# Prologue of the graph-attention kernel: lags of the feature-row pipeline, completion semaphores of the row-0 repair, per-row factor and the first-pass gate

A Trainium2 kernel in raw Bass, reviewed for correctness before it was run.

## The reference

~~~python
import numpy as np
import jax
import jax.numpy as jnp
def _softmax(x, axis=-1):
    return jax.nn.softmax(x, axis=axis)
def _gelu(x):
    return jax.nn.gelu(x, approximate=True)
def _silu(x):
    return jax.nn.silu(x)
def _sigmoid(x):
    return jax.nn.sigmoid(x)
def _layernorm(x, axis=-1, eps=1e-5):
    m = jnp.mean(x, axis=axis, keepdims=True)
    v = jnp.var(x, axis=axis, keepdims=True)
    return (x - m) / jnp.sqrt(v + eps)
def _scatter_add(tgt, idx, src, axis=0):
    return tgt.at[idx].add(src)
def _segment_sum(src, seg, n):
    return jax.ops.segment_sum(src, seg, n)
kernel_name = 'mk_adj_preln_d1_adj_256_281715'
def setup_inputs(seed: int = 0):
    np.random.seed(seed)
    _w = jnp.asarray
    def _rec_inputs():
        import jax
        import jax.numpy as jnp
        _gk = jax.random.key(seed)
        x = -0.0005207 + 1.001 * jax.random.normal(jax.random.fold_in(_gk, 1), (8192, 256), jnp.float32)
        _a = jax.random.bernoulli(jax.random.fold_in(_gk, 2), 0.00195312, (8192, 8192))
        _a = jnp.logical_or(_a, jnp.eye(8192, dtype=bool))
        _af = _a.astype(jnp.float32)
        adj = _af
        return x, adj
    x, adj = _rec_inputs()
    def _L0_gnn_setup():
        import jax, jax.numpy as jnp
        import numpy as np
        N = 8192
        F = 256
        NEG_INF = -9000000000000000.0
        ALPHA = 0.2
        THRESH = 1e-06
        key = jax.random.key(seed)
        k1, k2, k3, k4 = jax.random.split(key, 4)
        x = jax.random.normal(k1, (N, F), jnp.float32)
        h0 = jax.random.normal(k2, (N, F), jnp.float32)
        limit = float(np.sqrt(6.0 / (2 * F + 1)) * 1.414)
        a = jax.random.uniform(k3, (2 * F, 1), jnp.float32, -limit, limit)
        temp = jnp.zeros((5,), jnp.float32)
        adj = jax.random.bernoulli(k4, 0.005, (N, N)).astype(jnp.float32)
        adj = jnp.maximum(adj, jnp.eye(N, dtype=jnp.float32))
        return {'x': x, 'h0': h0, 'a': a, 'temp': temp, 'adj': adj, 'l': 1}
    _L0_gnn_all = _L0_gnn_setup()
    _L0_gnn_in = {k: v for k, v in _L0_gnn_all.items() if k in ('h0', 'a', 'temp', )}
    del _L0_gnn_all
    return {
        "x": x,
        "adj": adj,
        "L0_gnn_h0": _L0_gnn_in["h0"],
        "L0_gnn_a": _L0_gnn_in["a"],
        "L0_gnn_temp": _L0_gnn_in["temp"],
    }
def reference(x, adj, L0_gnn_h0, L0_gnn_a, L0_gnn_temp):
    import jax
    import jax.numpy as jnp
    def _L0_gnn_ref(x, h0, a, temp, adj, l):
        import jax, jax.numpy as jnp
        import numpy as np
        N = 8192
        F = 256
        NEG_INF = -9000000000000000.0
        ALPHA = 0.2
        THRESH = 1e-06
        Fdim = x.shape[1]
        feat_1 = x @ a[:Fdim]
        feat_2 = x @ a[Fdim:]
        e = jax.nn.leaky_relu(feat_1 + feat_2.T, ALPHA)
        att = jnp.where(adj > 0, e, NEG_INF)
        U = jax.nn.softmax(att, axis=1)
        P = 0.5 * U
        prop_u = U @ x
        rowsum = jnp.sum(U * P, axis=1)
        coe = jax.nn.sigmoid(temp)
        xi = x * rowsum[:, None]
        feat_odd = prop_u - xi
        feat_even = x + prop_u - xi
        feat = coe[2] * feat_odd + (1.0 - coe[2]) * feat_even
        sgn = jnp.sign(feat)
        mod = jnp.abs(feat)
        mod = jnp.where(mod > THRESH, mod - THRESH, 0.0)
        feat = mod * sgn
        pu = U @ feat
        feat_odd2 = feat - coe[3] * pu
        feat_even2 = pu + feat_odd2 * rowsum[:, None]
        feat_odd2 = coe[0] * feat_odd2 + (1.0 - coe[0]) * h0
        out = coe[1] * feat_even2 + (1.0 - coe[1]) * feat_odd2
        return out
    h = jnp.maximum(_layernorm(x, axis=-1), 0.0)
    x = x + _L0_gnn_ref(h, L0_gnn_h0, L0_gnn_a, L0_gnn_temp, adj, 1)
    return x
_drawn_inputs = setup_inputs
def setup_inputs(seed=0):
    import zlib
    import numpy as np
    out = dict(_drawn_inputs(seed))
    spreads = {'L0_gnn_temp': (0.0, 0.8)}
    factors = {}
    for name, (base, spread) in spreads.items():
        noise = np.random.default_rng([zlib.crc32(name.encode()), seed]).standard_normal(out[name].shape)
        drawn = base * np.exp(spread * noise) if base else spread * noise
        out[name] = jnp.asarray(drawn.astype(out[name].dtype))
    for name, factor in factors.items():
        out[name] = (out[name] * factor).astype(out[name].dtype)
    return out
~~~

## The kernel before

This version failed with a semaphore race:

~~~text
SemaphoreRace: Activation (I-1384) waits for semaphore $122 row0_in >= 16, which can be met by Activation (I-1375) (incremented it to 16) and also by Activation (I-1381) (incremented it to 32): on hardware the wait may pass after either.
~~~

~~~python
import concourse.bass as bass
from concourse import mybir
from contextlib import ExitStack
def graph_attention_layer(nc, x, adj, h0, a, temp, out):
    F32, F16, BF16 = mybir.dt.float32, mybir.dt.float16, mybir.dt.bfloat16
    ALU = mybir.AluOpType
    ACT = mybir.ActivationFunctionType
    AX = mybir.AxisListType
    P = 128
    N, F = x.shape
    TILES = N // P
    GROUP = 1024
    GPT = N // GROUP
    QPG = GROUP // P
    BODY = 3
    STEPS = BODY * GPT
    TURNS = TILES // BODY
    END = TILES * GPT - (TURNS - 1) * STEPS
    V_SLOTS = 12
    GROUPS = TILES * GPT
    CHUNK = 2 * GROUP
    CPT = N // CHUNK
    ADJ_SLOTS = 4
    PAIR_SLOTS = 4
    XG = 8
    NXG = TILES // XG
    BLK = 4
    NBLK = TILES // BLK
    F2_LAG = 3
    HALF = TILES // 2
    ALPHA, EPS, THRESH = 0.2, 1e-5, 1e-6
    H_SCALE = 2.0 ** 11
    U_SCALE = 2.0 ** 15
    FEAT_SCALE = 2.0 ** 10
    HI_LAG = 2
    SPLIT_LAG = GPT + 3
    STORE_LAG = SPLIT_LAG + 4
    BY_SCALAR = (3,)
    E1_AT = 5
    SD_AT = 23
    MAX_LAG = 2
    EARLY = 2
    E2_AT = 6
    MM_LAG = 3
    hs_dram = nc.dram_tensor("hs_scratch", (TILES, P, F), F32, kind="Internal").ap()
    ut_dram = nc.dram_tensor("ut_scratch", (TILES * GPT, P, 2 * GROUP), F16, kind="Internal").ap()
    fh_dram = nc.dram_tensor("feat_pair_scratch", (TILES, P, 2 * F), F16, kind="Internal").ap()
    ft_dram = nc.dram_tensor("feat_scratch", (TILES, P, F + 1), F32, kind="Internal").ap()
    x_t = x.rearrange("(t p) f -> t p f", p=P)
    h0_t = h0.rearrange("(t p) f -> t p f", p=P)
    out_t = out.rearrange("(t p) f -> t p f", p=P)
    adj_t = adj.rearrange("(t p) (g c) -> t g p c", p=P, c=GROUP)
    ctx = ExitStack()
    with ctx:
        def sb(name, shape, dt=F32):
            return ctx.enter_context(nc.sbuf_tensor(name, shape, dt))
        def pb(name, shape):
            return ctx.enter_context(nc.psum_tensor(name, shape, F32))
        def sem(name):
            return ctx.enter_context(nc.semaphore(name))
        rows = sb("rows", [P, 2, N])
        row_b, row_q = rows[:, 0, :], rows[:, 1, :]
        work = sb("work", [P, V_SLOTS + ADJ_SLOTS, GROUP])
        adj_sb = work[:, V_SLOTS:V_SLOTS + ADJ_SLOTS, :]
        xpair = sb("xpair", [P, TILES, 2 * F], F16)
        pair = sb("pair", [P, PAIR_SLOTS, 2, GROUP], F16)
        junk = sb("junk", [P, CHUNK], BF16)
        pu = sb("pu", [P, F])
        hrow = sb("hrow", [P, F + 1])
        fpair = sb("fpair", [P, 2 * F], F16)
        ident = sb("ident", [P, P])
        neg_ident = sb("neg_ident", [P, P], F16)
        c_all = sb("c_all", [P, TILES])
        vs = sb("vs", [P, BODY, GPT])
        sq_part = sb("sq_part", [P, BODY, CPT])
        small = sb("small", [P, 40])
        vsum, wden = small[:, 0:1], small[:, 1:2]
        rnorm = [small[:, 32 + i:33 + i] for i in range(BODY)]
        rbias = [small[:, 35 + i:36 + i] for i in range(BODY)]
        two_sq, s_row = small[:, 6:8], small[:, 8:9]
        gmax, ngmax, ngmax_q, gmax_c = (small[:, 9 + i:10 + i] for i in range(4))
        sig = small[:, 13:18]
        c1, nc3, m2s, k0, k_a, k_i = (small[:, 18 + i:19 + i] for i in range(6))
        om1, om0 = small[:, 24:25], small[:, 25:26]
        sq_sum = small[:, 26:27]
        acol = small[:, 28:32]
        acc = [pb(f"acc{i}", [P, 2 * F]) for i in range(BODY)]
        ps_t = [pb(f"ps_t{i}", [P, GROUP]) for i in range(2)]
        ps_f1 = pb("ps_f1", [P, TILES])
        gmax_ps = acc[2][:, 0:1]
        xs = work[:, :, :].rearrange("p a (t f) -> p (a t) f", f=F)
        stats = row_b[:, 0:TILES * 6].rearrange("p (t s) -> p t s", s=6)
        mv = row_b[:, TILES * 6:TILES * 8].rearrange("p (t s) -> p t s", s=2)
        ve, rstd, ytmp, hsc, nbias = (row_b[:, TILES * (8 + i):TILES * (9 + i)] for i in range(5))
        gblk = pu[:, 0:NBLK]
        one = ident[0:1, 0:1]
        h_t = [pair[:, i, :, :].rearrange("p a c -> p (a c)").bitcast(F32) for i in range(2)]
        a2_wide = hrow[:, 0:F].rearrange("p (k m) -> p k m", m=P)
        fx = rows[:, :, :].rearrange("p a n -> p (a n)").bitcast(F16).rearrange("p (t f) -> p t f", f=2 * F)
        ut_sb = work[:, :, :].rearrange("p a n -> p (a n)").bitcast(F16).rearrange("p (s c) -> p s c", c=4 * GROUP)
        ep = pair[:, :, :, :].rearrange("p s a c -> p (s a c)").bitcast(F32)[:, 0:8 * (F + 4)].rearrange(
            "p (s k f) -> p s k f", s=2, f=F + 4)
        names = """res_done pool_waited scratch_out id_done acol_in temp_in stats_done aggr_done ve_done sd_done rstd_chain nb_done relu_done
            h_hi h_lo ht_ps ht_sb f2_ps f1_done f2_sb blk_max gm_ps row0_in gm_chain row_done c_done a2_done
            sig_e coef_chain t_done v_done den_chain r_done norm_done sq_done tr_done hi_done lo_v lo_s
            mm_done e1_done pu_done pool_chain feat_done hs_in mm2_done e3_done
            out_done out_chain""".split()
        S = {n: sem(n) for n in names}
        x_in = [sem(f"x_in{i}") for i in range(NXG)]
        adj_in = [sem(f"adj_in{i}") for i in range(ADJ_SLOTS)]
        ut_out = [sem(f"ut_out{i}") for i in range(PAIR_SLOTS)]
        PAIRS = TILES // 2
        UT_SLOTS = 8
        QPT = GPT // 2
        ut_in = [sem(f"ut_in{i}") for i in range(UT_SLOTS)]
        fx_in = [sem(f"fx_in{i}") for i in range(NXG)]
        ep_in = [sem(f"ep_in{i}") for i in range(2)]
        o_out = [sem(f"o_out{i}") for i in range(2)]
        HS_STORED = 16 * NXG
        def wait_lo(eng, u, m):
            t, g = BODY * u + m // GPT, m % GPT
            by_s = [i for i in range(g + 1) if i in BY_SCALAR]
            if g in BY_SCALAR:
                eng.wait_ge(S["lo_s"], len(BY_SCALAR) * t + len(by_s))
            else:
                eng.wait_ge(S["lo_v"], (GPT - len(BY_SCALAR)) * t + g + 1 - len(by_s))
        HS_STORED = 16 * NXG
        POOL_OPS = 10
        def turns(eng, step, lag):
            for k in range(STEPS):
                step(0, k, True)
            with eng.Fori(1, TURNS) as u:
                for k in range(STEPS):
                    step(u, k, False)
            for k in range(STEPS, END + lag):
                step(TURNS - 1, k, False)
        def exists(m, first):
            return (m >= 0 or not first) and m < END
        block = ctx.enter_context(nc.Block())
        @block.sync
        def _(sp):
            for g in range(NXG):
                sp.dma_start(xs[:, g * XG:(g + 1) * XG, :],
                             x_t[g * XG:(g + 1) * XG].rearrange("t p f -> p t f")).then_inc(x_in[g], 16)
            for g in range(NXG):
                sp.wait_ge(S["relu_done"], XG * (g + 1))
                sp.dma_start(hs_dram[g * XG:(g + 1) * XG].rearrange("t p f -> p t f"),
                             xs[:, g * XG:(g + 1) * XG, :]).then_inc(S["scratch_out"], 16)
            sp.wait_ge(S["scratch_out"], HS_STORED)
            sp.wait_ge(S["h_lo"], NBLK)
            sp.wait_ge(S["ht_ps"], NBLK)
            for g in range(ADJ_SLOTS):
                sp.dma_start(adj_sb[:, g, :], adj_t[0, g]).then_inc(adj_in[g], 16)
            def step(u, k, first):
                if k < END and not (first and k < ADJ_SLOTS):
                    sp.wait_ge(S["v_done"], STEPS * u + k - ADJ_SLOTS + 1)
                    sp.dma_start(adj_sb[:, k % ADJ_SLOTS, :], adj_t[BODY * u + k // GPT, k % GPT])\
                        .then_inc(adj_in[k % ADJ_SLOTS], 16)
                m = k - STORE_LAG
                if exists(m, first):
                    wait_lo(sp, u, m)
                    sp.dma_start(ut_dram[STEPS * u + m], pair[:, m % PAIR_SLOTS].rearrange("p a c -> p (a c)"))\
                        .then_inc(ut_out[m % PAIR_SLOTS], 16)
                m = k - 2 * GPT
                if exists(m, first) and k % GPT == 3:
                    t = BODY * u + m // GPT
                    sp.wait_ge(S["scratch_out"], HS_STORED + 32 * t)
                    sp.dma_start(hrow[:, 0:F], hs_dram[t]).then_inc(S["hs_in"], 16)
            turns(sp, step, 2 * GPT)
            def load_fx(g):
                if g == 0:
                    sp.wait_ge(S["t_done"], GROUPS // 2)
                sp.wait_ge(S["scratch_out"], HS_STORED + 32 * XG * (g + 1))
                sp.dma_start(fx[:, g * XG:(g + 1) * XG, :],
                             fh_dram[g * XG:(g + 1) * XG].rearrange("t p f -> p t f")).then_inc(fx_in[g], 16)
            def load_ut(v, q, first):
                if not first:
                    sp.wait_ge(S["mm2_done"], UT_SLOTS * v + q - UT_SLOTS + 1)
                sp.dma_start(ut_sb[:, q, :].rearrange("p (g c) -> p g c", g=2),
                             ut_dram[bass.ds(2 * GPT * v + 2 * q, 2)].rearrange("g p c -> p g c"))\
                    .then_inc(ut_in[q], 16)
            def load_ep(v, par, first):
                t = 2 * v + par
                if not first:
                    sp.wait_ge(S["out_done"], t - 1)
                for i, src in enumerate((x_t[t], h0_t[t])):
                    sp.dma_start(ep[:, par, i, 0:F], src).then_inc(ep_in[par], 16)
                sp.dma_start(ep[:, par, 2, 0:F + 1], ft_dram[t]).then_inc(ep_in[par], 16)
            def store_out(v, par):
                sp.wait_ge(S["out_done"], 2 * v + par + 1)
                sp.dma_start(out_t[2 * v + par], ep[:, par, 3, 0:F]).then_inc(o_out[par], 16)
            sp.wait_ge(S["tr_done"], GROUPS)
            sp.wait_ge(S["sq_done"], GROUPS // 2)
            for i in range(PAIR_SLOTS):
                sp.wait_ge(ut_out[i], 16 * GROUPS // PAIR_SLOTS)
            for q in range(QPT):
                load_fx(2 * q)
                if q < QPT - 1:
                    load_fx(2 * q + 1)
                load_ut(0, q, True)
            load_fx(NXG - 1)
            sp.wait_ge(S["mm_done"], GROUPS)
            load_ep(0, 0, True)
            for q in range(QPT, 2 * QPT):
                load_ut(0, q, True)
            load_ep(0, 1, True)
            with sp.Fori(1, PAIRS) as v:
                for par in range(2):
                    for q in range(QPT):
                        load_ut(v, par * QPT + q, False)
                    load_ep(v, par, False)
                    store_out(v - 1, par)
            for par in range(2):
                store_out(PAIRS - 1, par)
            for par in range(2):
                sp.wait_ge(o_out[par], 16 * PAIRS)
        @block.gpsimd
        def _(pool):
            pool.memset(ident[:, :], 0.0).then_inc(S["id_done"], 1)
            pool.wait_ge(S["id_done"], 1)
            pool.affine_select(out=ident[:, :], in_=ident[:, :], compare_op=ALU.not_equal, fill=1.0, base=0,
                               pattern=[[-1, P]], channel_multiplier=1).then_inc(S["id_done"], 1)
            pool.wait_ge(S["id_done"], 2)
            pool.tensor_scalar(neg_ident[:, :], ident[:, :], -1.0, None, ALU.mult).then_inc(S["id_done"], 1)
            for b in range(NBLK):
                ts = slice(b * BLK, (b + 1) * BLK)
                pool.wait_ge(S["h_hi"], b + 1)
                pool.tensor_tensor(xpair[:, ts, F:2 * F], xs[:, ts, :], xpair[:, ts, 0:F], ALU.subtract)\
                    .then_inc(S["h_lo"], 1)
            pool.wait_ge(S["coef_chain"], 7)
            def wait(semaphore, value):
                pool.wait_ge(semaphore, value)
                pool.sem_inc(S["pool_waited"], 1)
            def epilogue(t, par, first):
                def then(op, i):
                    op.then_inc(S["pool_chain"], 1)
                    wait(S["pool_chain"], POOL_OPS * t + i)
                wait(S["sq_done"], CPT * (t + 1))
                then(pool.tensor_tensor(two_sq, sq_part[:, par, 0:2], sq_part[:, par, 2:4], ALU.add), 1)
                then(pool.tensor_tensor(sq_sum, two_sq[:, 0:1], two_sq[:, 1:2], ALU.add), 2)
                wait(S["hs_in"], 16 * (t + 1))
                then(pool.tensor_scalar(hrow[:, F:F + 1], sq_sum, 0.5, None, ALU.mult), 3)
                then(pool.tensor_scalar(s_row, hrow[:, F:F + 1], -1.0 / H_SCALE, m2s, ALU.mult, ALU.add), 4)
                then(pool.tensor_scalar(hrow[:, 0:F], hrow[:, 0:F], s_row, None, ALU.mult), 5)
                wait(S["pu_done"], t + 1)
                then(pool.tensor_tensor(hrow[:, 0:F], hrow[:, 0:F], pu[:, :], ALU.add), 6)
                then(pool.tensor_scalar(pu[:, :], hrow[:, 0:F], THRESH, -THRESH, ALU.min, ALU.max), 7)
                then(pool.tensor_tensor(hrow[:, 0:F], hrow[:, 0:F], pu[:, :], ALU.subtract), 8)
                then(pool.tensor_scalar(pu[:, :], hrow[:, 0:F], FEAT_SCALE, None, ALU.mult), 9)
                if not first:
                    wait(S["scratch_out"], HS_STORED + 32 * t)
                then(pool.tensor_copy(fpair[:, 0:F], pu[:, :]), 10)
                pool.tensor_tensor(fpair[:, F:2 * F], pu[:, :], fpair[:, 0:F], ALU.subtract)\
                    .then_inc(S["feat_done"], 1)
            for t in range(BODY):
                epilogue(t, t, t == 0)
            with pool.Fori(1, TURNS) as u:
                for par in range(BODY):
                    epilogue(BODY * u + par, par, False)
            epilogue(TILES - 1, (TILES - 1) % BODY, False)
        @block.scalar
        def _(act):
            act.dma_start(acol, a.rearrange("(w p) o -> p (w o)", p=P), allow_slow_non_contiguous=True)\
                .then_inc(S["acol_in"], 16)
            act.dma_start(sig, temp.partition_broadcast(P)).then_inc(S["temp_in"], 16)
            act.wait_ge(S["ve_done"], 1)
            act.activation(rstd[:, 0:HALF], ve[:, 0:HALF], ACT.Sqrt).then_inc(S["sd_done"], 1)
            def f2_out(b):
                act.wait_ge(S["f2_ps"], b + 1)
                act.activation(row_q[:, b * BLK * P:(b + 1) * BLK * P], acc[b % 2][:, :], ACT.Copy,
                               scale=1.0 / H_SCALE).then_inc(S["f2_sb"], 1)
            def fix_row0(b0, b1):
                act.wait_ge(S["f1_done"], b1)
                act.wait_ge(S["blk_max"], b1)
                cs = slice(b0 * BLK * P, b1 * BLK * P)
                act.dma_start(row_q[0:1, cs], row_q[1:2, cs]).then_inc(S["row0_in"], 16)
            for b in range(NBLK + F2_LAG):
                if b < NBLK:
                    for t in range(b * BLK, (b + 1) * BLK):
                        if t % HALF == 0:
                            act.wait_ge(S["nb_done"], t // HALF + 1)
                        act.activation(xs[:, t, :], xs[:, t, :], ACT.Relu, bias=nbias[:, t:t + 1],
                                       scale=hsc[:, t:t + 1]).then_inc(S["relu_done"], 1)
                        if t == SD_AT:
                            act.wait_ge(S["ve_done"], 2)
                            act.activation(rstd[:, HALF:TILES], ve[:, HALF:TILES], ACT.Sqrt)\
                                .then_inc(S["sd_done"], 1)
                if b == NBLK:
                    act.wait_ge(S["temp_in"], 16)
                    act.activation(sig, sig, ACT.Exp, scale=-1.0).then_inc(S["sig_e"], 1)
                if b >= F2_LAG:
                    f2_out(b - F2_LAG)
                if b == NBLK + F2_LAG - 2:
                    fix_row0(0, NBLK * (CPT - 1) // CPT)
            act.wait_ge(S["gm_chain"], 4)
            fix_row0(NBLK * (CPT - 1) // CPT, NBLK)
            act.wait_ge(S["f2_sb"], NBLK)
            for c in range(CPT):
                cs = slice(c * CHUNK, (c + 1) * CHUNK)
                if c == 0:
                    act.wait_ge(S["row0_in"], 16)
                if c == CPT - 1:
                    act.wait_ge(S["row0_in"], 32)
                act.activation(row_b[:, cs], row_q[:, cs], ACT.Exp, bias=ngmax).then_inc(S["row_done"], 1)
                act.wait_ge(S["row_done"], 2 * c + 1)
                act.activation(row_q[:, cs], row_q[:, cs], ACT.Exp, bias=ngmax_q, scale=ALPHA)\
                    .then_inc(S["row_done"], 1)
                if c == 0:
                    act.activation(c_all[:, :], ps_f1[:, :], ACT.Exp, bias=gmax_c,
                                   scale=1.0 - ALPHA).then_inc(S["c_done"], 1)
            def high(u, k, first):
                act.wait_ge(S["tr_done"], STEPS * u + k + 1)
                if not (first and k < PAIR_SLOTS):
                    act.wait_ge(S["mm_done"], STEPS * u + k - PAIR_SLOTS + 1)
                    act.wait_ge(ut_out[k % PAIR_SLOTS],
                                16 * (STEPS // PAIR_SLOTS * u + k // PAIR_SLOTS))
                act.activation(pair[:, k % PAIR_SLOTS, 0, :], ps_t[k % 2][:, :], ACT.Copy).then_inc(S["hi_done"], 1)
            def step(u, k, first):
                par, ck = (k // GPT) % BODY, (k % GPT) // 2
                s0 = k // 2 * 2 % V_SLOTS
                chunk = work[:, s0:s0 + 2, :].rearrange("p a c -> p (a c)")
                t, c = BODY * u + k // GPT, STEPS // 2 * u + k // 2
                if k < END and k % 2 == 0:
                    if k % GPT == 0:
                        act.wait_ge(S["r_done"], t + 1)
                    act.activation(chunk, chunk, ACT.Identity, bias=rbias[par], scale=rnorm[par])\
                        .then_inc(S["norm_done"], 1)
                if k < END and k % 2 == 1:
                    act.wait_ge(S["norm_done"], c + 1)
                    if k % GPT == 1 and not (first and k < BODY * GPT):
                        act.wait_ge(S["pool_chain"], POOL_OPS * (t - BODY) + 1)
                    if not (first and k == 1):
                        act.wait_ge(S["sq_done"], c)
                    act.activation(junk[:, :], chunk, ACT.Square, scale=1.0 / U_SCALE,
                                   accum_out=sq_part[:, par, ck:ck + 1]).then_inc(S["sq_done"], 1)
                m = k - HI_LAG - 1
                if exists(m, first) and m % GPT in BY_SCALAR:
                    act.wait_ge(S["res_done"], len(BY_SCALAR) * (BODY * u + m // GPT) + BY_SCALAR.index(m % GPT) + 1)
                    act.activation(pair[:, m % PAIR_SLOTS, 1, :], ps_t[m % 2][:, :], ACT.Copy).then_inc(S["lo_s"], 1)
                m = k - HI_LAG
                if exists(m, first):
                    high(u, m, first)
                m = k - 2 * GPT
                if exists(m, first) and k % GPT == 0:
                    t = BODY * u + m // GPT
                    act.wait_ge(S["feat_done"], t + 1)
                    act.dma_start(fh_dram[t], fpair[:, :]).then_inc(S["scratch_out"], 16)
                    act.dma_start(ft_dram[t], hrow[:, :]).then_inc(S["scratch_out"], 16)
                m = k - GPT
                if exists(m, first) and k % GPT == E1_AT:
                    t = BODY * u + m // GPT
                    act.wait_ge(S["mm_done"], GPT * (t + 1))
                    if not (first and t == 0):
                        act.wait_ge(S["feat_done"], t)
                    act.activation(pu[:, :], acc[m // GPT % BODY][:, F:2 * F], ACT.Copy,
                                   scale=1.0 / (U_SCALE * H_SCALE)).then_inc(S["e1_done"], 1)
            turns(act, step, GPT + 1)
            def phase2(v, par):
                t = 2 * v + par
                act.wait_ge(S["mm2_done"], QPT * (t + 1))
                if not (isinstance(t, int) and t == 0):
                    act.wait_ge(S["out_done"], t)
                act.activation(pu[:, :], acc[par][:, F:2 * F], ACT.Copy,
                               scale=1.0 / (U_SCALE * FEAT_SCALE)).then_inc(S["e3_done"], 1)
            act.wait_ge(S["feat_done"], TILES)
            phase2(0, 0)
            phase2(0, 1)
            with act.Fori(1, PAIRS) as v:
                phase2(v, 0)
                phase2(v, 1)
        @block.vector
        def _(dve):
            dve.wait_ge(S["acol_in"], 16)
            for k in range(2):
                dve.tensor_copy(a2_wide[:, k, 1:P], acol[:, 2 + k:3 + k].to_broadcast([P, P - 1]))\
                    .then_inc(S["a2_done"], 1)
                dve.tensor_copy(a2_wide[:, k, 0:1], acol[:, k:k + 1]).then_inc(S["a2_done"], 1)
            def layernorm_stats(g):
                ts = range(g * XG, (g + 1) * XG)
                dve.wait_ge(x_in[g], 16)
                for t in ts:
                    dve.bn_stats(stats[:, t, :], xs[:, t, :]).then_inc(S["stats_done"], 1)
                dve.wait_ge(S["stats_done"], XG * (g + 1))
                for t in ts:
                    dve.bn_aggr(mv[:, t, :], stats[:, t, :]).then_inc(S["aggr_done"], 1)
            def layernorm_scales(half):
                ts = slice(half * HALF, (half + 1) * HALF)
                chain = S["rstd_chain"]
                def then(op, i):
                    op.then_inc(chain, 1)
                    dve.wait_ge(chain, 5 * half + i)
                dve.wait_ge(S["sd_done"], half + 1)
                then(dve.reciprocal(rstd[:, ts], rstd[:, ts]), 1)
                then(dve.tensor_tensor(ytmp[:, ts], rstd[:, ts], rstd[:, ts], ALU.mult), 2)
                then(dve.tensor_tensor(ytmp[:, ts], ytmp[:, ts], ve[:, ts], ALU.mult), 3)
                then(dve.tensor_scalar(ytmp[:, ts], ytmp[:, ts], -0.5 * H_SCALE, 1.5 * H_SCALE, ALU.mult, ALU.add), 4)
                then(dve.tensor_tensor(hsc[:, ts], rstd[:, ts], ytmp[:, ts], ALU.mult), 5)
                dve.scalar_tensor_tensor(nbias[:, ts], mv[:, ts, 0], -1.0, hsc[:, ts], ALU.mult, ALU.mult)\
                    .then_inc(S["nb_done"], 1)
            def variances(half):
                ts = slice(half * HALF, (half + 1) * HALF)
                dve.wait_ge(S["aggr_done"], HALF * (half + 1))
                dve.tensor_scalar(ve[:, ts], mv[:, ts, 1], EPS, None, ALU.add).then_inc(S["ve_done"], 1)
            def block_max(b):
                dve.wait_ge(S["f2_sb"], b + 1)
                dve.reduce_max(gblk[:, b:b + 1], row_q[:, b * BLK * P:(b + 1) * BLK * P], AX.X)\
                    .then_inc(S["blk_max"], 1)
            def h_block(b):
                dve.wait_ge(S["ht_ps"], b + 1)
                if b >= 2:
                    dve.wait_ge(S["f2_ps"], b - 1)
                dve.tensor_copy(h_t[b % 2], ps_t[b % 2][:, :]).then_inc(S["ht_sb"], 1)
                dve.tensor_copy(xpair[:, b * BLK:(b + 1) * BLK, 0:F], xs[:, b * BLK:(b + 1) * BLK, :])\
                    .then_inc(S["h_hi"], 1)
                if b >= MAX_LAG:
                    block_max(b - MAX_LAG)
            for g in range(NXG // 2):
                layernorm_stats(g)
            variances(0)
            layernorm_scales(0)
            for b in range(EARLY):
                for g in range(NXG // 2 * b // EARLY, NXG // 2 * (b + 1) // EARLY):
                    layernorm_stats(NXG // 2 + g)
                h_block(b)
            variances(1)
            layernorm_scales(1)
            for b in range(EARLY, NBLK):
                h_block(b)
            done = [0]
            def then(name, op):
                done[0] += 1
                op.then_inc(S[name], 1)
                dve.wait_ge(S[name], done[0])
            dve.wait_ge(S["sig_e"], 1)
            then("coef_chain", dve.tensor_scalar(sig, sig, 1.0, None, ALU.add))
            then("coef_chain", dve.reciprocal(sig, sig))
            then("coef_chain", dve.tensor_scalar(m2s, sig[:, 2:3], -1.0 / H_SCALE, 1.0 / H_SCALE, ALU.mult, ALU.add))
            then("coef_chain", dve.tensor_scalar(nc3, sig[:, 3:4], -1.0, None, ALU.mult))
            then("coef_chain", dve.tensor_copy(c1, sig[:, 1:2]))
            then("coef_chain", dve.tensor_scalar(om1, sig[:, 1:2], -1.0, 1.0, ALU.mult, ALU.add))
            then("coef_chain", dve.tensor_scalar(om0, sig[:, 0:1], -1.0, 1.0, ALU.mult, ALU.add))
            then("coef_chain", dve.tensor_tensor(k0, om1, om0, ALU.mult))
            then("coef_chain", dve.tensor_tensor(k_a, om1, sig[:, 0:1], ALU.mult))
            for b in range(NBLK - MAX_LAG, NBLK):
                block_max(b)
            dve.wait_ge(S["blk_max"], NBLK)
            done[0] = 0
            then("gm_chain", dve.reduce_max(gmax, gblk, AX.X))
            dve.wait_ge(S["gm_ps"], 1)
            then("gm_chain", dve.tensor_scalar(ngmax, gmax_ps, -1.0, None, ALU.mult))
            then("gm_chain", dve.tensor_scalar(ngmax_q, gmax_ps, -ALPHA, None, ALU.mult))
            then("gm_chain", dve.tensor_scalar(gmax_c, gmax_ps, 1.0 - ALPHA, None, ALU.mult))
            dve.wait_ge(S["c_done"], 1)
            dve.wait_ge(S["scratch_out"], 16 * NXG)
            def step(u, k, first):
                par, g = (k // GPT) % BODY, k % GPT
                t = BODY * u + k // GPT
                slot = k % V_SLOTS
                if k < END and k % 2 == 0:
                    cs = slice(g * GROUP, g * GROUP + CHUNK)
                    if first and k < GPT:
                        dve.wait_ge(S["row_done"], g + 2)
                    if not (first and k < V_SLOTS):
                        dve.wait_ge(S["tr_done"], STEPS * u + k - V_SLOTS + 2)
                        dve.wait_ge(S["sq_done"], STEPS // 2 * u + (k - V_SLOTS) // 2 + 1)
                    dve.scalar_tensor_tensor(work[:, slot:slot + 2, :].rearrange("p a c -> p (a c)"), row_b[:, cs],
                                             c_all[:, bass.ds(t, 1)], row_q[:, cs], ALU.mult, ALU.max)\
                        .then_inc(S["t_done"], 1)
                    dve.wait_ge(S["t_done"], STEPS // 2 * u + k // 2 + 1)
                if k < END:
                    dve.wait_ge(adj_in[k % ADJ_SLOTS], 16 * (STEPS // ADJ_SLOTS * u + k // ADJ_SLOTS + 1))
                    dve.scalar_tensor_tensor(work[:, slot, :], adj_sb[:, k % ADJ_SLOTS, :], 0.0, work[:, slot, :],
                                             ALU.is_gt, ALU.mult, accum_out=vs[:, par, g:g + 1])\
                        .then_inc(S["v_done"], 1)
                if k < END and g == GPT - 1:
                    chain = S["den_chain"]
                    dve.wait_ge(S["v_done"], STEPS * u + k + 1)
                    dve.reduce_sum(vsum, vs[:, par, :], AX.X).then_inc(chain, 1)
                    dve.wait_ge(chain, 3 * t + 1)
                    dve.tensor_scalar(rbias[par], vsum, 0.0, U_SCALE / N, ALU.is_equal, ALU.mult).then_inc(chain, 1)
                    dve.wait_ge(chain, 3 * t + 2)
                    dve.scalar_tensor_tensor(wden, vsum, 1.0 / U_SCALE, rbias[par], ALU.mult, ALU.add)\
                        .then_inc(chain, 1)
                    dve.wait_ge(chain, 3 * t + 3)
                    dve.reciprocal(rnorm[par], wden).then_inc(S["r_done"], 1)
                m = k - SPLIT_LAG
                if exists(m, first) and m % GPT not in BY_SCALAR:
                    dve.wait_ge(S["hi_done"], STEPS * u + m + 1)
                    dve.tensor_tensor(pair[:, m % PAIR_SLOTS, 1, :], ps_t[m % 2][:, :], pair[:, m % PAIR_SLOTS, 0, :],
                                      ALU.subtract).then_inc(S["lo_v"], 1)
                m = k - 2 * GPT
                if exists(m, first) and g == E2_AT:
                    finish_pu(BODY * u + m // GPT, m // GPT % BODY, U_SCALE * H_SCALE, "e1_done", "pu_done")
            def finish_pu(t, par, scale, ready, done_name):
                dve.wait_ge(S[ready], t + 1)
                dve.scalar_tensor_tensor(pu[:, :], acc[par][:, 0:F], 1.0 / scale, pu[:, :], ALU.mult, ALU.add)\
                    .then_inc(S[done_name], 1)
            turns(dve, step, 2 * GPT)
            def phase2(v, par, first):
                t = 2 * v + par
                xt, h0t, ft, o = (ep[:, par, i, 0:F] for i in range(4))
                rowsum = ep[:, par, 2, F:F + 1]
                chain = S["out_chain"]
                def then(op, i):
                    op.then_inc(chain, 1)
                    dve.wait_ge(chain, 5 * t + i)
                dve.wait_ge(ep_in[par], 48 * (v + 1))
                then(dve.scalar_tensor_tensor(k_i, rowsum, c1, k_a, ALU.mult, ALU.add), 1)
                dve.wait_ge(S["e3_done"], t + 1)
                then(dve.scalar_tensor_tensor(pu[:, :], acc[par][:, 0:F], 1.0 / (U_SCALE * FEAT_SCALE), pu[:, :],
                                              ALU.mult, ALU.add), 2)
                if not first:
                    dve.wait_ge(o_out[par], 16 * v)
                then(dve.scalar_tensor_tensor(ft, pu[:, :], nc3, ft, ALU.mult, ALU.add), 3)
                then(dve.scalar_tensor_tensor(o, pu[:, :], c1, xt, ALU.mult, ALU.add), 4)
                then(dve.scalar_tensor_tensor(o, ft, k_i, o, ALU.mult, ALU.add), 5)
                dve.scalar_tensor_tensor(o, h0t, k0, o, ALU.mult, ALU.add).then_inc(S["out_done"], 1)
            phase2(0, 0, True)
            phase2(0, 1, True)
            with dve.Fori(1, PAIRS) as v:
                phase2(v, 0, False)
                phase2(v, 1, False)
        @block.tensor
        def _(pe):
            pe.wait_ge(S["id_done"], 2)
            pe.wait_ge(S["a2_done"], 4)
            pe.wait_ge(S["id_done"], 3)
            def f2_block(b):
                pe.wait_ge(S["ht_sb"], b + 1)
                if b >= 2:
                    pe.wait_ge(S["f2_sb"], b - 1)
                for k in range(2):
                    last = pe.matmul(acc[b % 2][:, :], a2_wide[:, k, :], h_t[b % 2][:, k * BLK * P:(k + 1) * BLK * P],
                                     start=(k == 0), stop=(k == 1))
                last.then_inc(S["f2_ps"], 1)
            def f1_block(b):
                pe.wait_ge(S["f2_sb"], b + 1)
                for t in range(b * BLK, (b + 1) * BLK):
                    last = pe.matmul(ps_f1[:, t:t + 1], row_q[0:1, t * P:(t + 1) * P], one, start=True, stop=True)
                last.then_inc(S["f1_done"], 1)
            for b in range(NBLK):
                pe.wait_ge(S["relu_done"], BLK * (b + 1))
                if b >= 2:
                    pe.wait_ge(S["ht_sb"], b - 1)
                for k in range(2):
                    for i in range(BLK):
                        c0 = (k * BLK + i) * P
                        last = pe.transpose(ps_t[b % 2][:, c0:c0 + P], xs[:, b * BLK + i, k * P:(k + 1) * P], ident[:, :])
                last.then_inc(S["ht_ps"], 1)
                if b >= 1:
                    f2_block(b - 1)
                if b > F2_LAG:
                    f1_block(b - F2_LAG - 1)
            f2_block(NBLK - 1)
            for b in range(NBLK - F2_LAG - 1, NBLK):
                f1_block(b)
            pe.wait_ge(S["gm_chain"], 1)
            pe.matmul(gmax_ps, ident[:, 1:2].to_broadcast([P, P]), gmax, start=True, stop=True).then_inc(S["gm_ps"], 1)
            pe.wait_ge(S["c_done"], 1)
            pe.wait_ge(S["h_lo"], NBLK)
            def products(bank, high, low, feats, start, stop):
                whole = lambda stop: pe.matmul(bank[:, :], high, feats, start=start, stop=stop)
                half = lambda: pe.matmul(bank[:, 0:F], low, feats[:, 0:F], start=False, stop=False)
                if stop:
                    half()
                    return whole(True)
                whole(False)
                return half()
            def step(u, k, first):
                if k < END:
                    if k % 2 == 0:
                        pe.wait_ge(S["norm_done"], STEPS // 2 * u + k // 2 + 1)
                    if not (first and k < 2):
                        wait_lo(pe, u, k - 2)
                    for q in range(QPG):
                        last = pe.matmul(ps_t[k % 2][:, q * P:(q + 1) * P], work[:, k % V_SLOTS, q * P:(q + 1) * P],
                                         ident[:, :], is_transpose=True, start=(q % 4 == 0), stop=(q % 4 == 3))
                    last.then_inc(S["tr_done"], 1)
                m = k - 1
                if exists(m, first) and m % GPT in BY_SCALAR:
                    pe.wait_ge(S["hi_done"], STEPS * u + m + 1)
                    for q in range(2):
                        qs = slice(q * 4 * P, (q + 1) * 4 * P)
                        last = pe.matmul(ps_t[m % 2][:, qs], neg_ident[:, :], pair[:, m % PAIR_SLOTS, 0, qs],
                                         start=False, stop=True, skip_group_check=True)
                    last.then_inc(S["res_done"], 1)
                m = k - MM_LAG
                if exists(m, first):
                    par, g = m // GPT % BODY, m % GPT
                    wait_lo(pe, u, m)
                    if g == 0 and not (first and m < BODY * GPT):
                        pe.wait_ge(S["pu_done"], BODY * u + m // GPT - BODY + 1)
                    for q in range(QPG):
                        j = g * QPG + q
                        last = products(acc[par], pair[:, m % PAIR_SLOTS, 0, q * P:(q + 1) * P],
                                        pair[:, m % PAIR_SLOTS, 1, q * P:(q + 1) * P], xpair[:, j, :],
                                        j == 0, j == TILES - 1)
                    last.then_inc(S["mm_done"], 1)
            turns(pe, step, MM_LAG)
            def phase2(v, par, first):
                t = 2 * v + par
                for q in range(QPT):
                    slot = par * QPT + q
                    if first and par == 0:
                        pe.wait_ge(fx_in[2 * q], 16)
                        pe.wait_ge(fx_in[2 * q + 1], 16)
                    if q == 0:
                        if first:
                            pe.wait_ge(S["pu_done"], TILES)
                        else:
                            pe.wait_ge(S["out_done"], t - 1)
                    pe.wait_ge(ut_in[slot], 16 * (v + 1))
                    for i in range(2 * QPG):
                        j = q * 2 * QPG + i
                        c0 = (i // QPG) * 2 * GROUP + (i % QPG) * P
                        last = products(acc[par], ut_sb[:, slot, c0:c0 + P], ut_sb[:, slot, c0 + GROUP:c0 + GROUP + P],
                                        fx[:, j, :], j == 0, j == TILES - 1)
                    last.then_inc(S["mm2_done"], 1)
            phase2(0, 0, True)
            phase2(0, 1, True)
            with pe.Fori(1, PAIRS) as v:
                phase2(v, 0, False)
                phase2(v, 1, False)
def kernel(x, adj, L0_gnn_h0, L0_gnn_a, L0_gnn_temp):
    import numpy as _np
    import concourse.bacc as _bacc
    from concourse import mybir as _mybir
    from concourse.bass_utils import run_bass_kernel_spmd as _run
    nc = _bacc.Bacc("TRN2", target_bir_lowering=False, num_devices=1, dynamic_dma_scratch_size=1024)
    given = {"x": x, "adj": adj, "h0": L0_gnn_h0, "a": L0_gnn_a, "temp": L0_gnn_temp}
    arrays, args = {}, []
    for name, value in given.items():
        v = _np.ascontiguousarray(value)
        arrays[f"in_{name}"] = v
        args.append(nc.dram_tensor(f"in_{name}", v.shape, _mybir.dt.from_np(v.dtype), kind="ExternalInput").ap())
    out = nc.dram_tensor("out_0", x.shape, _mybir.dt.float32, kind="ExternalOutput").ap()
    graph_attention_layer(nc, *args, out)
    r = _run(nc, [arrays], core_ids=[0])
    return r.results[0]["out_0"]
~~~

## The change

The change gives each of the two DMAs that replace row 0 of `row_q` its own completion semaphore, so that each wait has one producer. It shortens the prologue by copying the feature rows out after two blocks instead of three, giving the f1 column blocks their own lag, and computing the second half's Sqrt earlier. The f1 columns are now made with a PE transpose instead of a one-row matmul. `c_all` is computed before the exponential rows, and the Vector engine waits for the low halves of `xpair` before it overwrites `xs`.

~~~diff
--- before.py
+++ after.py
@@ -25,9 +25,10 @@
     XG = 8
     NXG = TILES // XG
     BLK = 4
     NBLK = TILES // BLK
-    F2_LAG = 3
+    F2_LAG = 2
+    F1_LAG = 2
     HALF = TILES // 2
     ALPHA, EPS, THRESH = 0.2, 1e-5, 1e-6
     H_SCALE = 2.0 ** 11
     U_SCALE = 2.0 ** 15
@@ -36,9 +37,9 @@
     SPLIT_LAG = GPT + 3
     STORE_LAG = SPLIT_LAG + 4
     BY_SCALAR = (3,)
     E1_AT = 5
-    SD_AT = 23
+    SD_AT = 15
     MAX_LAG = 2
     EARLY = 2
     E2_AT = 6
     MM_LAG = 3
@@ -100,9 +101,9 @@
         ut_sb = work[:, :, :].rearrange("p a n -> p (a n)").bitcast(F16).rearrange("p (s c) -> p s c", c=4 * GROUP)
         ep = pair[:, :, :, :].rearrange("p s a c -> p (s a c)").bitcast(F32)[:, 0:8 * (F + 4)].rearrange(
             "p (s k f) -> p s k f", s=2, f=F + 4)
         names = """res_done pool_waited scratch_out id_done acol_in temp_in stats_done aggr_done ve_done sd_done rstd_chain nb_done relu_done
-            h_hi h_lo ht_ps ht_sb f2_ps f1_done f2_sb blk_max gm_ps row0_in gm_chain row_done c_done a2_done
+            h_hi h_lo ht_ps ht_sb f2_ps f1_done f2_sb blk_max gm_ps row0_first row0_last gm_chain row_done c_done a2_done
             sig_e coef_chain t_done v_done den_chain r_done norm_done sq_done tr_done hi_done lo_v lo_s
             mm_done e1_done pu_done pool_chain feat_done hs_in mm2_done e3_done
             out_done out_chain""".split()
         S = {n: sem(n) for n in names}
@@ -268,13 +269,13 @@
             def f2_out(b):
                 act.wait_ge(S["f2_ps"], b + 1)
                 act.activation(row_q[:, b * BLK * P:(b + 1) * BLK * P], acc[b % 2][:, :], ACT.Copy,
                                scale=1.0 / H_SCALE).then_inc(S["f2_sb"], 1)
-            def fix_row0(b0, b1):
+            def fix_row0(b0, b1, done):
                 act.wait_ge(S["f1_done"], b1)
                 act.wait_ge(S["blk_max"], b1)
                 cs = slice(b0 * BLK * P, b1 * BLK * P)
-                act.dma_start(row_q[0:1, cs], row_q[1:2, cs]).then_inc(S["row0_in"], 16)
+                act.dma_start(row_q[0:1, cs], row_q[1:2, cs]).then_inc(S[done], 16)
             for b in range(NBLK + F2_LAG):
                 if b < NBLK:
                     for t in range(b * BLK, (b + 1) * BLK):
                         if t % HALF == 0:
@@ -290,25 +291,23 @@
                     act.activation(sig, sig, ACT.Exp, scale=-1.0).then_inc(S["sig_e"], 1)
                 if b >= F2_LAG:
                     f2_out(b - F2_LAG)
                 if b == NBLK + F2_LAG - 2:
-                    fix_row0(0, NBLK * (CPT - 1) // CPT)
+                    fix_row0(0, NBLK * (CPT - 1) // CPT, "row0_first")
             act.wait_ge(S["gm_chain"], 4)
-            fix_row0(NBLK * (CPT - 1) // CPT, NBLK)
+            fix_row0(NBLK * (CPT - 1) // CPT, NBLK, "row0_last")
             act.wait_ge(S["f2_sb"], NBLK)
+            act.activation(c_all[:, :], ps_f1[:, :], ACT.Exp, bias=gmax_c, scale=1.0 - ALPHA).then_inc(S["c_done"], 1)
             for c in range(CPT):
                 cs = slice(c * CHUNK, (c + 1) * CHUNK)
                 if c == 0:
-                    act.wait_ge(S["row0_in"], 16)
+                    act.wait_ge(S["row0_first"], 16)
                 if c == CPT - 1:
-                    act.wait_ge(S["row0_in"], 32)
+                    act.wait_ge(S["row0_last"], 16)
                 act.activation(row_b[:, cs], row_q[:, cs], ACT.Exp, bias=ngmax).then_inc(S["row_done"], 1)
                 act.wait_ge(S["row_done"], 2 * c + 1)
                 act.activation(row_q[:, cs], row_q[:, cs], ACT.Exp, bias=ngmax_q, scale=ALPHA)\
                     .then_inc(S["row_done"], 1)
-                if c == 0:
-                    act.activation(c_all[:, :], ps_f1[:, :], ACT.Exp, bias=gmax_c,
-                                   scale=1.0 - ALPHA).then_inc(S["c_done"], 1)
             def high(u, k, first):
                 act.wait_ge(S["tr_done"], STEPS * u + k + 1)
                 if not (first and k < PAIR_SLOTS):
                     act.wait_ge(S["mm_done"], STEPS * u + k - PAIR_SLOTS + 1)
@@ -450,9 +449,10 @@
             then("gm_chain", dve.tensor_scalar(ngmax, gmax_ps, -1.0, None, ALU.mult))
             then("gm_chain", dve.tensor_scalar(ngmax_q, gmax_ps, -ALPHA, None, ALU.mult))
             then("gm_chain", dve.tensor_scalar(gmax_c, gmax_ps, 1.0 - ALPHA, None, ALU.mult))
             dve.wait_ge(S["c_done"], 1)
-            dve.wait_ge(S["scratch_out"], 16 * NXG)
+            dve.wait_ge(S["scratch_out"], HS_STORED)
+            dve.wait_ge(S["h_lo"], NBLK)
             def step(u, k, first):
                 par, g = (k // GPT) % BODY, k % GPT
                 t = BODY * u + k // GPT
                 slot = k % V_SLOTS
@@ -535,9 +535,9 @@
                 last.then_inc(S["f2_ps"], 1)
             def f1_block(b):
                 pe.wait_ge(S["f2_sb"], b + 1)
                 for t in range(b * BLK, (b + 1) * BLK):
-                    last = pe.matmul(ps_f1[:, t:t + 1], row_q[0:1, t * P:(t + 1) * P], one, start=True, stop=True)
+                    last = pe.transpose(ps_f1[:, t:t + 1], row_q[0:1, t * P:(t + 1) * P], one)
                 last.then_inc(S["f1_done"], 1)
             for b in range(NBLK):
                 pe.wait_ge(S["relu_done"], BLK * (b + 1))
                 if b >= 2:
@@ -548,12 +548,12 @@
                         last = pe.transpose(ps_t[b % 2][:, c0:c0 + P], xs[:, b * BLK + i, k * P:(k + 1) * P], ident[:, :])
                 last.then_inc(S["ht_ps"], 1)
                 if b >= 1:
                     f2_block(b - 1)
-                if b > F2_LAG:
-                    f1_block(b - F2_LAG - 1)
+                if b > F1_LAG:
+                    f1_block(b - F1_LAG - 1)
             f2_block(NBLK - 1)
-            for b in range(NBLK - F2_LAG - 1, NBLK):
+            for b in range(NBLK - F1_LAG - 1, NBLK):
                 f1_block(b)
             pe.wait_ge(S["gm_chain"], 1)
             pe.matmul(gmax_ps, ident[:, 1:2].to_broadcast([P, P]), gmax, start=True, stop=True).then_inc(S["gm_ps"], 1)
             pe.wait_ge(S["c_done"], 1)
~~~

## The check

The check is the build for the chip, then a run in the instruction-level simulator with its race detector on. The run must end, and the outputs must be finite and agree with the reference within bounds. The ways it can end:

A. it passes
B. a data race: two accesses to the same memory (SBUF, PSUM or DRAM) that nothing orders, a PSUM bank conflict among them
C. a semaphore race: a wait that different increments can meet, or an increment or clear that is not ordered with a wait and can change what the wait sees
D. deadlock or hang: instructions wait on each other for ever, whether the build finds the cycle, the simulator stops, or the run times out
E. NaN or inf turns up in an output or on the way
F. wrong values: finite, but they differ from the reference by more than the check allows
G. a read of memory that was never written or still holds another tile's data, or an access out of bounds
H. the build refuses the kernel: no space, an operand or instruction that the hardware rules do not allow, or a check of the builder such as low-precision accumulation
I. the chip stops the program with an error

## The review, before the run

Constants: TILES=64, GPT=8, NBLK=16, CPT=4, HALF=32, F2_LAG=F1_LAG=2.

**Row-0 semaphores.** `row0_first` and `row0_last` each get one DMA of +16 and one wait for 16, so no other increment can meet either wait. The first DMA covers columns 0:6144, which chunks 0 to 2 read. The second covers 6144:8192, read only by chunk 3, which waits `row0_last`. While the second DMA is in flight, ACT touches other columns only.

**Data under those DMAs.** `fix_row0` waits `f1_done` and `blk_max` up to `b1`. PE's reads of row 0 and DVE's block maxima over those columns are therefore finished. DVE waited on `f2_sb` before each maximum, so ACT's writes of row 1 are ordered before the DMA reads them.

**Deadlock from the new lags.** This is the main risk.
- After relu 15, ACT waits `ve_done` 2. DVE first needs `h_block(0)` and `h_block(1)`, hence `ht_ps` 2, hence `relu_done` 8. Neither block takes the `b >= 2` wait or `block_max`, so there is no cycle.
- At iteration b, ACT runs `f2_out(b-2)` and needs `f2_ps` b-1. PE gives that at iteration b-1, which needs `relu_done` 4b, `ht_sb` b-1 and `f2_sb` b-3. All come from earlier ACT work.
- PE at iteration b runs `f1_block(b-3)` and needs `f2_sb` b-2, which ACT gives at its iteration b-1.
- At b=16, ACT waits `f1_done` 12 and `blk_max` 12. PE's iteration 14 runs `f1_block(11)`. DVE's `h_block(13)` runs `block_max(11)`.
- The loop ends at `f1_block(12)` and the tail runs 13 to 15, so `f1_done` reaches exactly 16.

**Earlier `c_all`.** It reads `ps_f1` after `f1_done` 16 and `gmax_c` after `gm_chain` 4. `c_done` now precedes the exponentials, but DVE still waits `row_done` g+2 before each chunk of the first tile. PE's release also stays safe: `f2_sb` 16 covers `acc[0]` and `acc[1]`, and `gm_chain` 4 covers `acc[2]`.

**Overwriting `xs` through `work`.** The last readers on other engines are Pool's low-half subtraction, PE's transposes and the scratch stores. DVE now waits `h_lo` 16 and `scratch_out` 128, and it waited `ht_ps` 16 in its last `h_block`. The `h_lo` wait closes a Pool read against DVE write that the old gate left open.

**Transpose form.** The input is [1,128], the identity [1,1] and the output [128,1], all fp32. This matches `out = in.T @ identity` with the same operand order as the old matmul. Each transpose may clear the bank's written-bits, but the Trainium skill's PSUM page says the data stay, and nothing accumulates in `ps_f1`. All 64 columns are written before the read.

**Space.** PSUM uses 3+4+1 = 8 banks. There are 86 semaphores. SBUF allocation is unchanged.

**Main pass, unchanged.**
- `turns` covers 21·24+8 = 512 groups, and the drained lags reach tile 63 on every engine.
- `work` reuse waits `tr_done` and `sq_done`. `ps_t` reuse waits `wait_lo(pe, u, k - 2)`.
- `pair` reuse waits `mm_done` and `ut_out`. `acc` reuse waits `pu_done`.
- `scratch_out` gets 32 per tile, and Pool holds the next tile until both stores land.
- `ep_in` counts 48 per trip, reissued only behind `out_done`.

**Second pass.** `fx` is loaded over `rows` after `t_done` 256. `ut_sb` is loaded after `tr_done` 512 and all `ut_out`. `ep` overlays `pair` after `mm_done` 512.

**Numerics.** max(c·row_b, row_q) is the leaky-ReLU exponential times a per-row constant, which normalisation removes. The f1 transpose moves fp32 without arithmetic. U·2^15 is at most 32768, inside fp16.

The place that deserves the least trust is the one-partition transpose together with the tightened prologue order. After that comes any later ordering fault that the earlier stop had hidden. None was found.

A 0.80, B 0.06, C 0.04, D 0.03, E 0.01, F 0.02, G 0.01, H 0.02, I 0.01

Forecast: A.

## The result

The version passed the check.

## Why

**What the earlier run decides.** The version before stopped on `row0_in`. Its tool text says the wait for 16 "can be met by Activation (I-1375) (incremented it to 16) and also by Activation (I-1381) (incremented it to 32)". In code order ACT issues both `fix_row0` DMAs before chunk 0 reaches its wait, so two increments of 16 could be outstanding there.

Now the DMAs count on `row0_first` and `row0_last`. Chunk 0 has `act.wait_ge(S["row0_first"], 16)` and chunk 3 has `act.wait_ge(S["row0_last"], 16)`, so one producer can meet each wait. Passing one name to both `fix_row0` calls and waiting on it for 16 and 32 would restore the pattern that was reported (not run).

**Which columns each wait protects.** The first DMA covers blocks 0 to 11, columns 0:6144, which chunks 0 to 2 read. The second covers 6144:8192, which only chunk 3 reads. While the first is in flight, `f2_out(15)` writes 7680:8192, and f1 blocks 12 to 15 start at 6144. `act.wait_ge(S["f1_done"], b1)` and `act.wait_ge(S["blk_max"], b1)` finish the readers of row 0 before it is overwritten.

**The earlier Sqrt.** With `SD_AT = 15`, ACT waits for `ve_done` 2 after it has issued 16 Relus. DVE reaches `variances(1)` after `h_block(0)` and `h_block(1)`. Those need `ht_ps` 2, and PE gives that at `relu_done` 8. With `SD_AT = 6` ACT would stop at `relu_done` 7, PE would wait for 8, and the three engines would hang (not run).

**The two lags.** ACT's iteration b runs `f2_out(b-2)`, fed by PE's iteration b-1, which needs 4b Relus. ACT has already issued 4b+4. `F2_LAG = 0` would need Relus of the next iteration (not run).

PE's loop runs `f1_block` 0 to 12 and its tail 13 to 15, so `f1_done` ends at 16. A tail that began one block late would stop at 15, and the second `fix_row0` would wait for ever (not run).

**`xs` reused as `work`.** The first `t_done` instruction writes slots 0 and 1, which are tiles 0 to 7 of `xs`. Pool reads them for the low halves. DVE's new `dve.wait_ge(S["h_lo"], NBLK)` orders the two.

Before, DVE's first dependence on `h_lo` was `adj_in`, which it waits for only after that first write. By reading, that write was unordered. The earlier run stopped at `row0_in`, so no run shows the gap being reported.

**Earlier `c_all`.** It reads `ps_f1` after `f1_done` 16 and `gmax_c` after `gm_chain` 4. `c_done` no longer implies any `row_done`, but DVE still has `dve.wait_ge(S["row_done"], g + 2)` for the first tile. Without that wait, DVE could read `row_b` before the exponentials (not run).

**Transposed f1.** The old matmul multiplied a [1,128] row by a [1,1] one. The transpose gives the same 128 values, and nothing accumulates in `ps_f1`.

**What is not settled.** The pass covers all the edits together. Only the shared semaphore is shown to have failed. Whether the `h_lo` wait was needed for the check, and whether the old matmul form would also pass, is not run. No timing is shown, so the gain from the shorter lags is unknown.

## On a chip

Nothing shown is a chip run, so the one-partition fp32 transpose against a [1,1] identity and the timing of the shorter prologue remain open there. The residual matmuls with `start=False` after the main-pass transposes need the written-bits to be set; the PSUM page of the Trainium skill reports that an fp32 transpose set them on trn2. The ScalarE page gives measured Exp and Sqrt errors of tens of ULP or more, and no run here compares those tables with the simulator's.

## The review in hindsight

The review was right. The deciding step was the first one: each DMA now has its own semaphore, and "no other increment can meet either wait". It then matched each DMA's column range to the chunks that read it.

It went on to count the new lags to the end: `f1_done` 12 and 16, `blk_max` 12, `ht_ps` 2 against `relu_done` 8. That removed the deadlock it called the main risk. It also noticed that the `h_lo` wait closes an order the old gate lacked, which the earlier report could not show.

Its count "There are 86 semaphores" also holds. `names` holds 50, and the lists add 8 + 4 + 4 + 8 + 8 + 2 + 2 = 36, so the code makes 86, well under the 256 per core in the skill.

## What to carry to other kernels

When two DMAs can be in flight on one semaphore, a wait for the first one's count can be met by the second. Where the first has to be waited for alone, give each its own semaphore, and check that each wait covers exactly the bytes read after it. When a software-pipeline lag changes, recount loop and tail against the final wait, and compare each engine's blocking wait with the work it has already issued. After a run that stopped at its first fault, review the buffer reuse behind that point as if it had never been tested.
